# A change to a kernel

A Trainium2 kernel in raw Bass. Each change is traced through the code before it is run; then its result is given, and at the end why.

## The inputs

From the reference program:

~~~python
kernel_name = 'mk_hybrid_d4_jaxref_r8_8521d3'
~~~

The reference program's inputs, by name, type and shape:

~~~text
L0_attn_a_X: float32 [8, 512, 128]
L0_attn_a_Wq: float32 [128, 128]
L0_attn_a_Wv: float32 [128, 128]
L0_attn_a_q_norm_w: float32 [16, 8]
L0_attn_a_v_norm_w: float32 [16, 8]
L0_attn_b_Wq: float32 [128, 128]
L0_attn_b_Wk: float32 [128, 128]
L0_attn_b_Wv: float32 [128, 128]
L0_ffn_gate_w: float32 [8, 128]
L0_ffn_expert_bias: float32 [8]
L0_ffn_w_up: float32 [8, 512, 128]
L0_ffn_w_down: float32 [8, 128, 512]
L1_attn_a_Wqkv: float32 [128, 384]
L1_attn_a_bqkv: float32 [384]
L1_attn_a_Wout: float32 [128, 128]
L1_attn_a_bout: float32 [128]
L1_attn_b_Wk: float32 [128, 128]
L1_attn_b_Wq: float32 [128, 128]
L1_attn_b_Wv: float32 [128, 128]
L1_ffn_Wg: float32 [128, 8]
L1_ffn_bg: float32 [8]
L1_ffn_W1: float32 [8, 128, 512]
L1_ffn_b1: float32 [8, 512]
L1_ffn_W2: float32 [8, 512, 128]
L1_ffn_b2: float32 [8, 128]
L2_attn_a_Wq: float32 [128, 128]
L2_attn_a_bq: float32 [128]
L2_attn_a_Wk: float32 [128, 128]
L2_attn_a_bk: float32 [128]
L2_attn_a_Wv: float32 [128, 128]
L2_attn_a_bv: float32 [128]
L2_attn_a_Wo: float32 [128, 128]
L2_attn_a_bo: float32 [128]
L2_attn_b_w_qkv: float32 [128, 384]
L2_attn_b_w_proj: float32 [128, 128]
L2_attn_b_b_proj: float32 [128]
L2_attn_b_ln_gamma: float32 [128]
L2_attn_b_ln_beta: float32 [128]
L2_ffn_w_gate: float32 [352, 128]
L2_ffn_w_up: float32 [352, 128]
L2_ffn_w_down: float32 [128, 352]
L3_attn_a_qkv_w: float32 [384, 128]
L3_attn_a_qkv_b: float32 [384]
L3_attn_a_proj_w: float32 [128, 128]
L3_attn_a_proj_b: float32 [128]
L3_attn_b_w_norm_in: float32 [128]
L3_attn_b_w_norm_out: float32 [128]
L3_attn_b_router_w1: float32 [128, 64]
L3_attn_b_router_w2: float32 [64, 3]
L3_attn_b_router_b2: float32 [3]
L3_attn_b_ttt_w1: float32 [128, 32]
L3_attn_b_ttt_b1: float32 [32]
L3_attn_b_ttt_w2: float32 [32, 32]
L3_attn_b_ttt_b2: float32 [32]
L3_attn_b_lambdas: float32 [8]
L3_attn_b_slr_wq1: float32 [128, 32]
L3_attn_b_slr_wq2: float32 [128, 32]
L3_attn_b_slr_wk1: float32 [128, 32]
L3_attn_b_slr_wk2: float32 [128, 32]
L3_attn_b_slr_wv: float32 [128, 32]
L3_attn_b_slr_wo: float32 [32, 128]
L3_attn_b_slr_lam: float32 []
L3_attn_b_landmarks: float32 [64, 128]
L3_attn_b_mix_w: float32 [256, 128]
L3_attn_b_bus_compress: float32 [128, 128]
L3_attn_b_bus_expand: float32 [128, 128]
L3_attn_b_bus_publish: float32 [128, 128]
L3_ffn_w_gate: float32 [352, 128]
L3_ffn_w_up: float32 [352, 128]
L3_ffn_w_down: float32 [128, 352]
~~~

## The kernel

This version passes the check below. Parts that the changes do not touch are left out, as marked.

~~~python
import math
from contextlib import ExitStack
import numpy as np
import concourse.bass as bass
from concourse import mybir
FP32 = mybir.dt.float32
BF16 = mybir.dt.bfloat16
I32 = mybir.dt.int32
U32 = mybir.dt.uint32
ALU = mybir.AluOpType
ACT = mybir.ActivationFunctionType
AX = mybir.AxisListType
B, S, D = 8, 512, 128
# ... lines 14 to 16 left out
H, HD = 16, 8
PAIRS = H // 2
# ... lines 19 to 29 left out
class Signal:
    def __init__(self, sem):
        self.sem, self.base, self.per = sem, PRIME, 0
    def begin(self, per):
        self.per = per
# ... lines 35 to 38 left out
    def upto(self, n):
        return self.base + n
    def end(self, rounds):
        self.base += rounds * self.per
class Chain:
    def __init__(self, signal, eng, i, passed=None):
        self.s, self.eng, self.i, self.k, self.passed = signal, eng, i, 0, passed
    def link(self, ins):
        self.k += 1
        ins.then_inc(self.s.sem, 1)
        self.eng.wait_ge(self.s.sem, self.s.at(self.i, self.k))
        if self.passed is not None:
            self.eng.sem_inc(self.passed, 1)
    def close(self):
        assert self.k <= self.s.per, (self.k, self.s.per)
        if self.s.per > self.k:
            self.eng.sem_inc(self.s.sem, self.s.per - self.k)
class Core:
# ... lines 57 to 62 left out
    def begin(self, **per):
        out = []
        for name, n in per.items():
            s = self.signals[name]
            s.begin(n)
            out.append(s)
        return out
    def end(self, rounds, signals):
        for s in signals:
            s.end(rounds)
SIGNALS = [
# ... lines 74 to 80 stand in the diff
    "state_used", "sum_ready", "pool_ready", "xq_ready", "xqT_in_psum", "mul_done",
    "decayed", "repeated", "silu_ready", "route_in_psum", "route_max", "route_exp", "route_ready",
    "land_max", "land_exp", "mixed_ready", "output_ready", "mean_in_psum",
]
def token_view(ap):
    return ap.rearrange("b (t p) d -> p (b t) d", p=P)
LATER = {"l0f_up": "room_up", "l0f_down": "room_down", "l1f_up": "room_up", "l1f_down": "room_down"}
def load_stage(core, dram):
    nc = core.nc
    core.pool_passed = core.ctx.enter_context(nc.semaphore("pool_passed"))
    core.w = {}
    core.X = core.sb("X", [P, NT, D])
    core.XN = core.sb("XN", [P, NT, D])
    core.XNT = core.sb("XNT", [P, NT * P])
    core.identf = core.sb("identf", [P, P])
    core.identb = core.sb("identb", [P, P], BF16)
    core.mask_qk = core.sb("mask_qk", [P, P], BF16)
    core.mask_kq = core.sb("mask_kq", [P, P], BF16)
    core.half_ident = core.sb("half_ident", [P, 2, P], BF16)
    core.half_qk = core.sb("half_qk", [P, 2, P], BF16)
    core.ones_rows = core.sb("ones_rows", [24, S], BF16)
    core.keep_kq = core.sb("keep_kq", [P, P])
    core.ones = core.sb("ones", [P, P])
    core.iota8 = core.sb("iota8", [P, 8])
    core.minus_half = core.sb("minus_half", [P, 8])
    core.w_inT = core.sb("w_inT", [P, 2 * HID])
    core.w_outT = core.sb("w_outT", [P, 3, D])
    core.G = core.sb("G", [P, NT, 8])
    core.room_up = core.sb("room_up", [P, 8, S])
    core.room_down = core.sb("room_down", [P, 8, TB, D])
    core.loads2 = core.ctx.enter_context(nc.semaphore("weights2_loaded"))
    core.work_base = None
    made = core.ctx.enter_context(nc.semaphore("constants_made"))
    done = core.ctx.enter_context(nc.semaphore("x_loaded"))
    core.loads = core.ctx.enter_context(nc.semaphore("weights_loaded"))
    core.dram, core.loads2_count = dram, 0
    dram_now = {name: src for name, src in dram.items() if name not in LATER}
    core.loads_pending = 16 * (len(dram_now) - 1)
    for name, src in dram_now.items():
        if name != "X":
            core.w[name] = core.sb(name, [P if n == 0 else x for n, x in enumerate(src.shape)])
    with nc.Block() as block:
        @block.sync
        def _(sp):
            sp.dma_start(core.X[:, :, :], token_view(dram["X"])).then_inc(done, 16)
            for name, src in dram_now.items():
                if name != "X":
                    dst = core.w[name][tuple(slice(0, x) for x in src.shape)]
                    sp.dma_start(dst, src).then_inc(core.loads, 16)
            sp.wait_ge(done, 16)
# ... lines 131 to 135 left out
        def _(pool):
# ... lines 137 to 156 left out
            pool.memset(core.ones_rows[:, :], 1.0).then_inc(made, 1)
# ... lines 158 to 166 left out
def store_stage(core, out):
    nc = core.nc
    stored = core.ctx.enter_context(nc.semaphore("stored"))
    with nc.Block() as block:
        @block.sync
        def _(sp):
            sp.dma_start(token_view(out), core.X[:, :, :]).then_inc(stored, 16)
            sp.wait_ge(stored, 16)
def norm_stage(core, name):
    nc = core.nc
    with ExitStack() as ctx:
# ... lines 178 to 184 left out
        sig = core.begin(dve_step=16, stats_ready=2, rstd_ready=2, norm_ready=2, normT_in_psum=2,
# ... lines 186 to 188 left out
        if core.loads_pending:
            pending, core.loads_pending = core.loads_pending, 0
            @block.sync
            def _(sp):
                sp.wait_ge(core.loads, pending)
# ... lines 194 to 236 left out
    core.end(R, sig)
Q_ROWS = ((0, 8, 24), (16, 40), (32,))
K_ROWS = ((0, 16, 32), (8, 40), (24,))
STACK = 48
M_ROW = 48
def heads_attention_stage(core, name, w, wo=None, bo=None, qk_bias=None, v_bias=None, rope=None, eps=0.0,
                          out_norm=None, grouped=False):
    nc = core.nc
    scale = 1.0 if grouped else 1.0 / math.sqrt(HD)
    causal = not grouped
# ... lines 247 to 250 left out
    NC = len(k_chunks)
    L = 2 * NC
    QUADS = 4
    STEPS = QUADS * L
    ALL = B * STEPS
    width = [sum(S - first_q[k] for k in c) for c in k_chunks]
# ... lines 257 to 263 stand in the diff
        def psum(n, shape, dt=FP32):
            return ctx.enter_context(nc.psum_tensor(f"{name}_{n}", shape, dt))
        room = [core.room_up[:, :, :].rearrange("p a b -> p (a b)").bitcast(BF16),
                core.room_down[:, :, :, :].rearrange("p a b c -> p (a b c)").bitcast(BF16)]
        qs, ks = [[part[:, u * PAIRS * S:(u + 1) * PAIRS * S].rearrange("p (c s) -> p c s", s=S) for u in range(2)]
                  for part in room]
        turn = [[sb(f"{n}_turn{k}", [P, S]) for k in range(2)] for n in "qk"]
        piece = [[sb(f"{n}_piece{k}", [P, S], BF16) for k in range(3)] for n in "qk"]
        v_row = [sb(f"v1_{u}", [P, TB, VROW]) for u in range(2)]
        v1 = [x[:, :, 0:H * VW].rearrange("p t (h c) -> p t h c", c=VW) for x in v_row]
        E = sb("E", [P, 4 * (sum(width[0:3]))])
# ... lines 275 to 285 left out
        y = sb("y", [P, TB, D])
        if normed:
            stats = sb("stats", [P, TB, 6])
            mv = sb("mv", [P, TB, 2])
            var = sb("var", [P, TB])
# ... lines 291 to 309 stand in the diff
        started = own.enter_context(nc.semaphore(f"{name}_started"))
        if grouped:
            flat_stored = own.enter_context(nc.semaphore(f"{name}_flat_stored"))
            regrouped = [own.enter_context(nc.semaphore(f"{name}_{n}_regrouped")) for n in "qk"]
        block = ctx.enter_context(nc.Block())
        def steps():
            for T in range(-2 * STEPS, ALL + L + 3):
                yield T, T // STEPS, T // L % QUADS, T % L
        def spare_uses(b, g, l):
            if g == 0:
                if 0 <= b + 2 < B:
                    if l == 0:
                        yield "q", b + 2
                    if l == 1 and rope is not None:
# ... lines 324 to 328 left out
                if l == 4 and 0 <= b + 2 < B and rope is not None:
# ... lines 330 to 343 left out
        use = {}
        for T, b, g, l in steps():
            for what in spare_uses(b, g, l):
                use[what] = len(use)
        def in_spare(eng, what, n):
            eng.wait_ge(spare_ready.sem, spare_ready.upto(use[what, n] + 1))
# ... lines 350 to 370 stand in the diff
                for hh in range(2):
                    sp.dma_start(qs[b % 2][64 * hh + M_ROW:64 * hh + M_ROW + 3, 4 * half:4 * half + 4, :],
# ... lines 373 to 410 stand in the diff
                    for hh in range(2):
                        r = slice(64 * hh, 64 * hh + M_ROW + 3)
                        mm = pe.matmul(ps_t[:, hh, off:off + n], ks[b % 2][r, j, kt * P:(kt + 1) * P],
                                       qs[b % 2][r, j, first_q[kt]:S], start=True, stop=True)
                    off += n
                mm.then_inc(scoresT_ready.sem, 1)
            def scores(n):
                b, g, l = n // STEPS, n // L % QUADS, n % L
                c, p = l // 2, l % 2
# ... lines 420 to 426 stand in the diff
                    for hh in range(2):
                        r = slice(64 * hh, 64 * hh + STACK)
                        mm = pe.matmul(ps[:, hh, off:off + keys[qt]], qs[b % 2][r, j, qt * P:(qt + 1) * P],
                                       ks[b % 2][r, j, 0:keys[qt]], start=True, stop=not causal, skip_group_check=True)
                    if causal:
                        for h in range(2):
                            for hh in range(2):
                                r = slice(64 * hh, 64 * hh + 64)
                                mm = pe.matmul(ps[:, hh, off + P * qt:off + P * (qt + 1)], core.half_ident[r, h, :],
                                               core.half_qk[r, h, :], start=False, stop=(h == 1), skip_group_check=True)
                    off += keys[qt]
                mm.then_inc(scores_ready.sem, 1)
            def values(n):
                G, c = n // NC, n % NC
                b, g = G // QUADS, G % QUADS
                pe.wait_ge(probs_ready.sem, probs_ready.upto(2 * n + 2))
                if causal:
                    pe.wait_ge(probs_kept.sem, probs_kept.upto(2 * n + 2))
                if c == 0:
                    pe.wait_ge(pv_read.sem, pv_read.upto(G))
                    if g == 0:
                        pe.wait_ge(spare_read.sem, spare_read.upto(use["v", b] + 1))
# ... lines 449 to 458 left out
            def spare(what, n):
                pe.wait_ge(spare_read.sem, spare_read.upto(use[what, n]))
                if what in ("q", "q_swapped", "k", "k_swapped"):
                    k = ("q", "q_swapped", "k", "k_swapped").index(what) if rope is not None else "qk".index(what)
                    mm = pe.matmul(ps_x[:, :], w[:, k * P:(k + 1) * P], core.XNT[:, n * S:(n + 1) * S], start=True, stop=True)
                elif what == "v":
                    k = 4 if rope is not None else 2
# ... lines 466 to 468 left out
                elif what == "max":
                    pe.wait_ge(max_ready.sem, max_ready.upto(n + 1))
# ... lines 471 to 473 left out
                elif what == "back":
                    pe.wait_ge(pv_read.sem, pv_read.upto(n + 1))
                    for t in range(TB):
                        mm = pe.transpose(ps_x[:, t * P:(t + 1) * P], oT[:, t * P:(t + 1) * P], core.identf[:, :])
                elif what == "attnT":
                    for t in range(TB):
                        mm = pe.transpose(ps_x[:, t * P:(t + 1) * P], ao[:, t, :], core.identf[:, :])
                else:
                    for t in range(TB):
                        mm = pe.matmul(ps_x[:, t * P:(t + 1) * P], aoT[:, t * P:(t + 1) * P], wo[:, :], start=True, stop=True)
                mm.then_inc(spare_ready.sem, 1)
# ... lines 485 to 492 stand in the diff
                    spare(what, n)
        @block.scalar
        def _(act):
            act.wait_ge(started, 2)
            def exponentials(T, b, g, l):
                c, p = l // 2, l % 2
                n = T // 2
                act.wait_ge(scoresT_ready.sem, scoresT_ready.upto(T + 1))
                if n >= 3:
                    act.wait_ge(pv_ready.sem, pv_ready.upto(n - 2))
                act.activation(probs(n % 3, c, 0)[:, 2 * p:2 * p + 2, :], ps_t[:, :, 0:width[c]],
                               ACT.Exp, scale=scale).then_inc(probs_ready.sem, 1)
            def read_group(G):
                act.wait_ge(pv_ready.sem, pv_ready.upto(NC * (G + 1)))
                if G > 0:
                    in_spare(act, "back", G - 1)
                act.activation(oT[:, :], ps_v[:, :], ACT.Copy).then_inc(pv_read.sem, 1)
            def read_projection(what, n):
                a = "qk".index(what)
# ... lines 512 to 523 stand in the diff
                    exponentials(T, b, g, l)
                if g == 0 and rope is None and 0 <= b + 2 < B and l in (0, 2):
                    read_projection("qk"[l // 2], b + 2)
                if g == 1 and l == 0 and projected and 0 <= b - 1 < B:
                    in_spare(act, "attnT", b - 1)
                    act.activation(aoT[:, :], ps_x[:, :], ACT.Copy).then_inc(spare_read.sem, 1)
                if g == 1 and l == 3 and 0 <= b < B or g == 3 and l == 2 and 0 <= b + 1 < B:
# ... lines 531 to 534 left out
                    act.activation(mT[:, :], ps_xb[0:24, 0:S], ACT.Copy).then_inc(spare_read.sem, 1)
                if l == 2 and 0 <= QUADS * b + g - 1 < QUADS * B:
                    read_group(QUADS * b + g - 1)
                if g == 1 and l == 5 and v_bias is None and 0 <= b + 1 < B:
                    n = b + 1
                    in_spare(act, "v", n)
                    if n >= 2:
                        act.wait_ge(pv_ready.sem, pv_ready.upto((n - 1) * QUADS * NC))
                    if grouped:
                        for i in range(4):
                            for j in range(4):
                                src = ps_x[32 * i:32 * i + 32, :].rearrange("p (t k j d) -> p k t j d", t=4, k=4, j=4)[:, :, :, j, :]
                                dst = v1[n % 2][32 * j:32 * j + 32, :, i::4, 0:HD]
                                a = act.activation(dst, src, ACT.Copy)
                    else:
                        a = act.activation(v1[n % 2][:, :, :, 0:HD], ps_x[:, :].rearrange("p (t h d) -> p t h d", t=TB, d=HD), ACT.Copy)
                    a.then_inc(spare_read.sem, 1)
        @block.gpsimd
        def _(pool):
# ... lines 554 to 556 left out
            def keep(T, b, g, l):
                c, p = l // 2, l % 2
                pool.wait_ge(probs_ready.sem, probs_ready.upto(T + 1))
                e = probs(T // 2 % 3, c, 0)[:, 2 * p:2 * p + 2, :]
                off = 0
                for kt in k_chunks[c]:
                    here = e[:, :, off:off + P]
                    kept = pool.affine_select(out=here, in_=here, compare_op=ALU.is_ge, fill=0.0, base=0,
# ... lines 565 to 596 stand in the diff
                x = core.XN[:, n * TB:(n + 1) * TB, :]
                pool.tensor_tensor(x, x, over_tokens(bo[:, :]), ALU.add).then_inc(bias_added.sem, 1)
            def finish_output(n):
                x = (core.XN if grouped else core.X)[:, n * TB:(n + 1) * TB, :]
                if normed or grouped:
                    pool.wait_ge(out_ready.sem, out_ready.upto(n + 1))
                else:
                    pool.wait_ge(spare_read.sem, spare_read.upto(use["out", n] + 1))
                if normed:
                    for k, op in enumerate((ALU.mult, ALU.add)):
                        ch.link(pool.tensor_tensor(y[:, :, :], y[:, :, :], over_tokens(out_norm[:, k * D:(k + 1) * D]), op))
                pool.tensor_tensor(x, x, y[:, :, :], ALU.add).then_inc(out_read.sem, 1)
            for T, b, g, l in steps():
# ... lines 610 to 617 stand in the diff
                if g == 3 and l == 0 and normed and 0 <= b < B:
                    add_bias(b)
                if g == 3 and l == 3 and 0 <= b - 1 < B:
                    finish_output(b - 1)
            if normed:
                pool.wait_ge(stats_ready.sem, stats_ready.upto(B))
                pool.tensor_tensor(rstd[:, :], var[:, :], core.minus_half[:, 0:TB], ALU.pow).then_inc(rstd_ready.sem, 1)
            finish_output(B - 1)
            pool_step.per = ch.k
        @block.vector
        def _(dve):
            ch = Chain(dve_step, dve, 0)
            def maxima(n):
                b, g, l = n // STEPS, n // L % QUADS, n % L
                c, j = l // 2, 2 * g + l % 2
                dve.wait_ge(scores_ready.sem, scores_ready.upto(n + 1))
# ... lines 634 to 637 left out
                e.then_inc(scores_read.sem, 1)
            def split_maxima(n):
                b, half = n // 2, n % 2
                dve.wait_ge(scores_read.sem, scores_read.upto(b * STEPS + (2 * half + 2) * L))
                if n >= 1:
                    in_spare(dve, "max", n - 1)
                src = negm[:, :, :, 4 * half:4 * half + 4]
                for k in range(3):
                    place = m_piece[:, :, :, k, :]
                    e = dve.tensor_copy(place, src)
                    if k == 2:
                        e.then_inc(max_ready.sem, 1)
                        break
                    ch.link(e)
                    dst = (m_rest, m_tmp)[k][:, :, :, :]
                    ch.link(dve.tensor_tensor(dst, src, place, ALU.subtract))
                    src = dst
            def rotate(what, n):
# ... lines 656 to 669 stand in the diff
                pv = ps_x[:, :].rearrange("p (t h c) -> p t h c", t=TB, c=32)
                if eps:
                    ch.link(dve.tensor_scalar(den[:, :, :], pv[:, :, :, HD], eps, None, ALU.add))
                    ch.link(dve.reciprocal(rec[:, :, :], den[:, :, :]))
                else:
                    ch.link(dve.reciprocal(rec[:, :, :], pv[:, :, :, HD]))
                r = rec[:, :, :].rearrange("p t (h a) -> p t h a", a=1).broadcast_to([P, TB, 4, HD])
# ... lines 677 to 679 left out
                dve.tensor_tensor(ao[:, :, c:c + 32].rearrange("p t (h d) -> p t h d", d=HD),
                                  pv[:, :, :, 0:HD], r, ALU.mult).then_inc(spare_read.sem, 1)
            def ungroup(n):
                dve.wait_ge(spare_read.sem, spare_read.upto(use["back", QUADS * n + 3] + 1))
                if n >= 1:
                    dve.wait_ge(out_read.sem, out_read.upto(n))
                for i in range(4):
                    for j in range(4):
                        src = ao[:, :, :].rearrange("p k (t i d) -> p t k i d", t=4, i=4)[32 * j:32 * j + 32, :, :, i, :]
                        dst = y[:, :, :].rearrange("p t (k j d) -> p t k j d", k=4, j=4)[32 * i:32 * i + 32, :, :, j, :]
                        e = dve.tensor_copy(dst, src)
                e.then_inc(out_ready.sem, 1)
            def add_output(n):
                in_spare(dve, "out", n)
                po = ps_x[:, :].rearrange("p (t d) -> p t d", t=TB)
                if n >= 1:
                    dve.wait_ge(out_read.sem, out_read.upto(n))
                if not normed:
                    dve.tensor_tensor(y[:, :, :], po, bo[:, :].rearrange("p (a d) -> p a d", a=1).broadcast_to([P, TB, D]),
                                      ALU.add).then_inc(spare_read.sem, 1)
                    return
                dve.wait_ge(bias_added.sem, bias_added.upto(n + 1))
                dve.tensor_tensor(y[:, :, :], core.XN[:, n * TB:(n + 1) * TB, :], po, ALU.add).then_inc(spare_read.sem, 1)
                dve.wait_ge(spare_read.sem, spare_read.upto(use["out", n] + 1))
# ... lines 704 to 710 left out
            def normalise(n):
                dve.wait_ge(rstd_ready.sem, rstd_ready.upto(n + 1))
                for t in range(TB):
                    e = dve.tensor_scalar(y[:, t, :], y[:, t, :], mv[:, t, 0:1], rstd[:, t:t + 1], ALU.subtract, ALU.mult)
                e.then_inc(out_ready.sem, 1)
            for T, b, g, l in steps():
                if 0 <= T + 3 * L < ALL:
                    maxima(T + 3 * L)
                if l == 4 and 0 <= QUADS * b + g - 1 < QUADS * B:
                    weighted(QUADS * b + g - 1)
                if g == 0 and 0 <= b + 2 < B:
                    if rope is not None and l in (0, 1, 2, 5):
# ... lines 723 to 728 stand in the diff
                    split_maxima(2 * b + 1)
                if g == 1 and l == 2 and projected and 0 <= b - 1 < B:
                    add_output(b - 1)
                if g == 1 and l == 5 and v_bias is not None and 0 <= b + 1 < B:
                    n = b + 1
                    in_spare(dve, "v", n)
                    if n >= 2:
                        dve.wait_ge(pv_ready.sem, pv_ready.upto((n - 1) * QUADS * NC))
                    dve.tensor_tensor(v1[n % 2][:, :, :, 0:HD], ps_x[:, :].rearrange("p (t h d) -> p t h d", t=TB, d=HD),
                                      v_bias[:, :].rearrange("p (a h d) -> p a h d", a=1, d=HD).broadcast_to([P, TB, H, HD]),
                                      ALU.add).then_inc(spare_read.sem, 1)
                if g == 2 and l == L - 1 and 0 <= b + 1 < B:
                    split_maxima(2 * (b + 1))
                if g == 3 and l == 0 and normed and 0 <= b - 1 < B:
                    normalise(b - 1)
            if normed:
                normalise(B - 1)
            dve_step.per = ch.k
# ... lines 747 to 753 stand in the diff
    stats_ready.per = rstd_ready.per = B * normed
    out_ready.per = B * (normed or grouped)
    out_read.per = B
    core.end(1, sig)
def batch_norm_stage(core, name):
    nc = core.nc
    with ExitStack() as ctx:
# ... lines 761 to 774 left out
        sig = core.begin(dve_step=12, stats_ready=1, out_ready=1, sum_ready=1, rstd_ready=1)
        dve_step, stats_ready, out_ready, sum_ready, rstd_ready = sig
        made = ctx.enter_context(nc.semaphore(f"{name}_made"))
# ... lines 778 to 814 left out
def single_head_attention_stage(core, name, w):
    nc = core.nc
    scale = 1.0 / math.sqrt(D)
    with ExitStack() as ctx:
# ... lines 819 to 836 left out
        sig = core.begin(dve_step=32, xT_ready=1, proj_in_psum=1, proj_read=2, qv_ready=1, scores_ready=TB, max_ready=TB,
# ... lines 838 to 848 left out
        def _(pe):
            with pe.Fori(0, B) as i:
# ... lines 851 to 857 left out
                for qt in range(TB):
# ... lines 859 to 861 left out
                    pe.matmul(ps_s[qt % 2][:, qt * P:n], core.identb[:, :], core.mask_qk[:, :],
                              start=False, stop=True, skip_group_check=True).then_inc(scores_ready.sem, 1)
# ... lines 864 to 875 left out
        def _(act):
            with act.Fori(0, B) as i:
                act.wait_ge(proj_in_psum.sem, proj_in_psum.at(i, 0))
                act.activation(xT[:, :], core.XNT[:, bass.ds(i * S, S)], ACT.Copy).then_inc(xT_ready.sem, 1)
                act.wait_ge(scores_ready.sem, scores_ready.at(i, 0))
# ... lines 881 to 883 left out
                for qt in range(TB):
                    n = P * (qt + 1)
                    act.wait_ge(max_ready.sem, max_ready.at(i, qt + 1))
# ... lines 887 to 890 left out
        def _(dve):
            with dve.Fori(0, B) as i:
# ... lines 893 to 899 left out
                for qt in range(TB):
                    dve.wait_ge(scores_ready.sem, scores_ready.at(i, qt + 1))
                    ch.link(dve.tensor_reduce(m[:, qt:qt + 1], ps_s[qt % 2][:, 0:P * (qt + 1)], AX.X, ALU.max, negate=True))
                    dve.tensor_scalar(negm[:, qt:qt + 1], m[:, qt:qt + 1], scale, None, ALU.mult).then_inc(max_ready.sem, 1)
# ... lines 904 to 916 left out
def linear_attention_stage(core, name, w, norm_w, head_mask, block_mask):
    nc = core.nc
    with ExitStack() as ctx:
# ... lines 920 to 940 left out
        sig = core.begin(dve_step=16, xT_ready=1, proj_in_psum=1, stats_ready=1, rstd_ready=1, qv_ready=1,
# ... lines 942 to 947 left out
        def _(pe):
            with pe.Fori(0, B) as i:
# ... lines 950 to 961 left out
                def scores(h):
                    r = slice(32 * (h // 4), 32 * (h // 4) + 32)
                    pe.wait_ge(scores_read.sem, scores_read.at(i, h - NA + 1))
                    for t in range(TB):
                        mm = pe.matmul(ps_s[h % NA][:, t, :], xT[r, t * P:(t + 1) * P], qTm[r, h % 4, t * P:(t + 1) * P],
                                       start=True, stop=True)
                    mm.then_inc(scores_ready.sem, 1)
# ... lines 969 to 975 left out
                for h in range(H):
                    if h + NA - 1 < H:
                        scores(h + NA - 1)
                    pe.wait_ge(scores_read.sem, scores_read.at(i, h + 1))
# ... lines 980 to 1000 left out
        def _(dve):
            with dve.Fori(0, B) as i:
# ... lines 1003 to 1008 left out
                dve.tensor_scalar(ms[:, :, :], ms[:, :, :], 1.0 / HD, 1e-8, ALU.mult, ALU.add).then_inc(stats_ready.sem, 1)
# ... lines 1010 to 1020 left out
                for h in range(H):
                    dve.wait_ge(scores_ready.sem, scores_ready.at(i, h + 1))
                    dve.wait_ge(pv_ready.sem, pv_ready.at(i, h - NA + 1))
                    dve.tensor_tensor(A[:, h % NA, :, :], ps_s[h % NA][:, :, :], keep, ALU.mult).then_inc(scores_read.sem, 1)
                dve.wait_ge(pv_ready.sem, pv_ready.at(i, H))
# ... lines 1026 to 1031 left out
def batch_attention_stage(core, name, w, bias, wo, bo):
# ... lines 1033 to 1035 left out
    with ExitStack() as ctx:
# ... lines 1037 to 1041 left out
        qkv = sb("qkv", [P, B, 3 * D])
# ... lines 1043 to 1055 left out
        sig = core.begin(dve_step=32, xT_ready=1, proj_in_psum=B, proj_read=B, gate_ready=1, exp_ready=1,
# ... lines 1057 to 1079 left out
        def _(act):
            with act.Fori(0, TB) as i:
# ... lines 1082 to 1084 left out
                act.wait_ge(scores_ready.sem, scores_ready.at(i, 1))
# ... lines 1086 to 1091 left out
        def _(dve):
            with dve.Fori(0, TB) as i:
                ch = Chain(dve_step, dve, i)
                dve.memset(sc[:, :, :, :], NEG)
                for b in range(B):
                    dve.wait_ge(proj_in_psum.sem, proj_in_psum.at(i, b + 1))
                    dve.tensor_tensor(qkv[:, b, :], ps_p[b % 4][:, :], bias[:, :], ALU.add).then_inc(proj_read.sem, 1)
                dve.wait_ge(proj_read.sem, proj_read.at(i, B))
                qk = qkv[:, :, 0:2 * D].rearrange("p b (h d) -> p b h d", d=HD)
# ... lines 1101 to 1115 left out
                dve.tensor_tensor(sc[:, :, :, :], sc[:, :, :, :],
                                  top[:, :, :].rearrange("p b (h a) -> p b h a", a=1).broadcast_to([P, B, H, B]),
                                  ALU.subtract).then_inc(scores_ready.sem, 1)
# ... lines 1119 to 1141 left out
def mixer_stage(core, name, w, meanT):
# ... lines 1143 to 1146 left out
    with ExitStack() as ctx:
# ... lines 1148 to 1194 left out
        sig = core.begin(dve_step=48, stats_ready=2, rstd_ready=2, norm_ready=1, normT_in_psum=1, normT_ready=1,
                         decayed=1, repeated=1, proj_in_psum=1, proj_read=2, qv_ready=1, silu_ready=1,
                         route_in_psum=1, route_max=1, route_exp=1, route_ready=1, land_max=1, land_exp=1,
                         scores_ready=8, max_ready=8, probs_ready=8, attn_ready=TB, attnT_in_psum=TB, attnT_ready=TB,
# ... lines 1199 to 1203 left out
        started = ctx.enter_context(nc.semaphore(f"{name}_started"))
        block = ctx.enter_context(nc.Block())
        @block.tensor
        def _(pe):
            with pe.Fori(0, B) as i:
# ... lines 1209 to 1230 left out
                for qt in range(TB):
                    for a in range(2):
                        n = 2 * qt + a
                        pe.wait_ge(probs_ready.sem, probs_ready.at(i, n - 1))
                        pe.matmul(ps_s[a][:, :], qT[DH * a:DH * a + DH, qt * P:(qt + 1) * P], kT[DH * a:DH * a + DH, :],
                                  start=True, stop=True).then_inc(scores_ready.sem, 1)
# ... lines 1237 to 1255 left out
        def _(act):
            act.wait_ge(started, 1)
            with act.Fori(0, B) as i:
# ... lines 1259 to 1275 left out
                for qt in range(TB):
                    for a in range(2):
                        n = 2 * qt + a
                        act.wait_ge(max_ready.sem, max_ready.at(i, n + 1))
# ... lines 1280 to 1295 left out
        def _(dve):
# ... lines 1297 to 1309 left out
            with dve.Fori(0, B) as i:
# ... lines 1311 to 1347 left out
                for qt in range(TB):
                    for a in range(2):
                        n = 2 * qt + a
                        dve.wait_ge(scores_ready.sem, scores_ready.at(i, n + 1))
                        ch.link(dve.tensor_reduce(m[:, n:n + 1], ps_s[a][:, :], AX.X, ALU.max, negate=True))
                        dve.tensor_scalar(negm[:, n:n + 1], m[:, n:n + 1], scale, None, ALU.mult).then_inc(max_ready.sem, 1)
# ... lines 1354 to 1371 left out
def bus_stage(core, name, w, meanT):
    nc = core.nc
    with ExitStack() as ctx:
# ... lines 1375 to 1382 left out
        in_psum = ctx.enter_context(nc.semaphore(f"{name}_in_psum"))
        copied = ctx.enter_context(nc.semaphore(f"{name}_copied"))
# ... lines 1385 to 1406 left out
def gates_stage(core, name, w, bias, top2, b2=None):
    nc = core.nc
    NE = 8
    with ExitStack() as ctx:
# ... lines 1411 to 1429 left out
        sig = core.begin(dve_step=32, xT_ready=1, proj_in_psum=1, proj_read=1, gate_ready=1, exp_ready=int(top2),
# ... lines 1431 to 1515 left out
def experts_stage(core, name, up, down, b1=None, out_norm=False):
    nc = core.nc
    NE, NC = 8, 4
    with ExitStack() as ctx:
# ... lines 1520 to 1530 left out
        sig = core.begin(dve_step=64, up_ready=NE * NC, act_ready=NE * NC, down_ready=NE, down_read=NE,
# ... lines 1532 to 1610 left out
def expert_weights_stage(core, layer):
    with core.nc.Block() as block:
        @block.sync
        def _(sp):
            for name, room in ((f"{layer}_up", core.room_up), (f"{layer}_down", core.room_down)):
                core.w[name] = room
                src = core.dram[name]
                sp.dma_start(room[tuple(slice(0, x) for x in src.shape)], src).then_inc(core.loads2, 16)
# ... lines 1619 to 1635 left out
def quantize(ch, dve, out, x, v, power, scale, inv):
    rows, blocks = scale.shape
    def wide(s):
        return s.rearrange("p (n a) -> p n a", a=1).broadcast_to([rows, blocks, BLOCK])
    ch.link(dve.tensor_reduce(scale, x, AX.X, ALU.max, apply_absolute_value=True))
# ... lines 1641 to 1649 left out
def quantized_weights_stage(core, name, w_in, w_out):
# ... lines 1651 to 1653 left out
    with ExitStack() as ctx:
# ... lines 1655 to 1664 left out
        sig = core.begin(dve_step=32, quant_ready=2, quantT_in_psum=1)
# ... lines 1666 to 1692 left out
def quantized_ffn_stage(core, name):
# ... lines 1694 to 1696 left out
    with ExitStack() as ctx:
# ... lines 1698 to 1710 left out
        ps_x = ctx.enter_context(nc.psum_tensor(f"{name}_ps_x", [P, S], FP32))
# ... lines 1712 to 1714 left out
        sig = core.begin(dve_step=32, xq_ready=1, xqT_in_psum=1, xT_ready=1, up_ready=TB, act_ready=TB, mul_done=TB,
# ... lines 1716 to 1817 left out
def attention_program(nc, dram, out, stages):
    with ExitStack() as ctx:
        core = Core(nc, ctx)
        for name in SIGNALS:
            core.signals[name] = Signal(ctx.enter_context(nc.semaphore(name)))
# ... lines 1823 to 1860 left out
def whole(stage, *args):
    return lambda core: stage(core, *args)
STAGES = [
# ... lines 1864 to 1878 left out
    whole(layer3_ffn, "l3fb", False),
]
def rope_table():
    pos = np.arange(S, dtype=np.float32)
    inv = (1.0 / np.float32(10000.0) ** (np.arange(0, HD, 2, dtype=np.float32) / np.float32(HD))).astype(np.float32)
    ang = (pos[:, None] * inv[None, :]).astype(np.float32)
    cos, sin = np.cos(ang), np.sin(ang)
    table = np.stack([np.repeat(cos, 2, axis=1), np.stack([-sin, sin], -1).reshape(S, HD)], 1)
    return table.astype(np.float32)
def lay_out(a):
    c = np.ascontiguousarray
    w = {}
    def put(name, x):
        w[name] = c(x)
    def row(x):
        return np.broadcast_to(c(x).reshape(1, -1), (P, x.size))
    put("X", a["L0_attn_a_X"])
    hh, half, d, c4 = np.meshgrid(np.arange(2), np.arange(2), np.arange(HD), np.arange(4), indexing="ij")
    head = 2 * (4 * half + c4) + hh
    order, swapped = (head * HD + d).reshape(-1), (head * HD + (d ^ 1)).reshape(-1)
    put("rope", rope_table()[:, :, order % HD].transpose(2, 1, 0))
    def rotated(w3, b3, name):
        put(f"{name}_w", np.concatenate([w3[0][:, order], w3[0][:, swapped], w3[1][:, order], w3[1][:, swapped], w3[2]], 1))
        put(f"{name}_qk_bias", np.stack([b3[0][order], b3[0][swapped], b3[1][order], b3[1][swapped]], 1))
        put(f"{name}_v_bias", row(b3[2]))
    put("rope_batch", np.broadcast_to(rope_table()[None, :B], (P, B, 2, HD)))
    put("l0a_w", np.concatenate([a["L0_attn_a_Wq"].T, a["L0_attn_a_Wv"].T], 1))
    put("l0a_norm_w", row(np.stack([a["L0_attn_a_q_norm_w"], a["L0_attn_a_v_norm_w"]])))
# ... lines 1907 to 1913 stand in the diff
    put("l0f_down", a["L0_ffn_w_down"].reshape(8, D, 4, P).transpose(3, 0, 2, 1))
    put("l1a_w", a["L1_attn_a_Wqkv"])
    put("l1a_bias", row(a["L1_attn_a_bqkv"]))
    put("l1a_wo", a["L1_attn_a_Wout"])
    put("l1a_bo", row(a["L1_attn_a_bout"]))
    put("l1b_w", np.concatenate([a[f"L1_attn_b_W{n}"] for n in "qkv"], 1))
# ... lines 1920 to 1922 left out
    put("l1f_b1", a["L1_ffn_b1"].reshape(8, 4, P).transpose(2, 0, 1))
    put("l1f_down", a["L1_ffn_W2"].reshape(8, 4, P, D).transpose(2, 0, 1, 3))
    put("l1f_b2", a["L1_ffn_b2"])
    rotated([a[f"L2_attn_a_W{n}"].T for n in "qkv"], [a[f"L2_attn_a_b{n}"] for n in "qkv"], "l2a")
    put("l2a_wo", a["L2_attn_a_Wo"].T)
    put("l2a_bo", row(a["L2_attn_a_bo"]))
    wq, wk, wv = np.split(a["L2_attn_b_w_qkv"], 3, axis=1)
    put("l2b_w", np.concatenate([wq[:, order], wk[:, order], wv], 1))
    put("l2b_wo", a["L2_attn_b_w_proj"])
    put("l2b_bo", row(a["L2_attn_b_b_proj"]))
    put("l2b_gb", row(np.stack([a["L2_attn_b_ln_gamma"], a["L2_attn_b_ln_beta"]])))
    for n in "23":
        put(f"l{n}f_in", np.concatenate([a[f"L{n}_ffn_w_gate"], a[f"L{n}_ffn_w_up"]], 0)
            .reshape(8, 88, D).transpose(1, 0, 2))
        put(f"l{n}f_out", a[f"L{n}_ffn_w_down"])
    rotated(np.split(a["L3_attn_a_qkv_w"].T, 3, axis=1), np.split(a["L3_attn_a_qkv_b"], 3), "l3a")
    put("l3a_wo", a["L3_attn_a_proj_w"].T)
    put("l3a_bo", row(a["L3_attn_a_proj_b"]))
    put("l3b_norm_w", row(np.stack([a["L3_attn_b_w_norm_in"], a["L3_attn_b_w_norm_out"]])))
# ... lines 1942 to 1952 left out
def kernel(**inputs):
# ... lines 1954 to 1957 left out
    for name, x in lay_out({k: np.asarray(v) for k, v in inputs.items()}).items():
        arrays[f"in_{name}"] = x
        dram[name] = nc.dram_tensor(f"in_{name}", x.shape, FP32, kind="ExternalInput").ap()
# ... lines 1961 to 1964 left out
~~~

## The check

Each version is built for the chip and then run in the instruction-level simulator with its race detector on. The run must end, and the outputs must be finite and agree with the reference within bounds. A version can fail by a data race, a semaphore race, a deadlock, NaN or inf, wrong values, a read of memory that it has not written, or a refusal by the build. The simulator fills memory that was never written with NaN and refuses most reads of bytes that still belong to an earlier tile. The race detector takes semaphore waits and drains, with what follows from them, as order. Queue order serves between TensorE's matmuls and transposes, except in the row-tile case below; on another engine it does not order a compute instruction's write after an earlier compute instruction's read, whatever the distance. It also counts as data races, when nothing orders them, two engines on one PSUM bank and 32-partition quadrant, reads included; two matmuls from different row tiles of one tiling mode into one bank and quadrant; and two Pool instructions in which different Q7 cores both read or both write the same 16 partitions, the cores being counted from each operand's start partition. A wait on an engine's compute instruction covers its earlier compute instructions. Most reads of SBUF or PSUM bytes last written under another tensor's name are refused, padding included.

## Change 1, to the kernel above

~~~diff
--- before.py
+++ after.py
@@ -74,7 +74,7 @@
     "dve_step", "act_step", "pool_step", "stats_ready", "rstd_ready", "norm_ready", "normT_in_psum",
     "normT_ready", "xT_ready", "proj_in_psum", "proj_read", "rotated", "k_ready", "qv_ready",
     "qkT_in_psum", "qkT_ready", "scores_ready", "scores_read", "probs_kept", "spare_ready", "spare_read", "first_piece",
-    "pieces_ready", "bias_added", "max_ready", "q2T_in_psum", "q2T_ready",
+    "q_pieces_ready", "k_pieces_ready", "bias_added", "max_ready", "q2T_in_psum", "q2T_ready",
     "scoresT_ready", "probs_ready", "pv_ready", "pv_read", "pvT_ready", "pvT_read", "attn_ready", "attnT_in_psum",
     "attnT_ready", "out_ready", "out_read", "up_ready", "act_ready", "down_ready", "down_read",
     "gate_ready", "exp_ready", "quant_ready", "quantT_in_psum", "quantT_ready", "state_ready",
@@ -257,7 +257,7 @@
     VW = HD + 1
     VROW = H * VW + 32 - VW
     projected, normed = wo is not None, out_norm is not None
-    COPIES = 16 * 2 * sum(len(rows) for rows in Q_ROWS + K_ROWS)
+    PLACES = sum(len(rows) for rows in Q_ROWS)
     with ExitStack() as ctx:
         def sb(n, shape, dt=FP32):
             return ctx.enter_context(nc.sbuf_tensor(f"{name}_{n}", shape, dt))
@@ -291,19 +291,22 @@
             rstd = sb("rstd", [P, TB])
         if grouped:
             flat = [sb(f"{n}_flat", [P, S]) for n in "qk"]
-            scratch = nc.dram_tensor(f"{name}_scratch", [2, H, HD, 16, 32], FP32).ap()
+            scratch = nc.dram_tensor(f"{name}_scratch", [2, H, HD * 16, 32], FP32).ap()
+        stack = nc.dram_tensor(f"{name}_stack", [2, 4, STACK, 4, S], BF16).ap()
         ps_s = [psum(f"ps_s{n}", [P, 2, S]) for n in range(2)]
         ps_t = psum("ps_t", [P, 2, S])
         ps_v = psum("ps_v", [P, S])
         ps_x = psum("ps_x", [P, S])
         ps_xb = ps_x[:, :].bitcast(BF16)
-        sig = core.begin(spare_ready=1, spare_read=1, first_piece=1, pieces_ready=1, scores_ready=1, scores_read=1,
+        sig = core.begin(spare_ready=1, spare_read=1, first_piece=1, q_pieces_ready=1, k_pieces_ready=1, scores_ready=1, scores_read=1,
                          max_ready=1, scoresT_ready=1, probs_ready=1, probs_kept=1, pv_ready=1, pv_read=1,
                          bias_added=1, stats_ready=1, rstd_ready=1, out_ready=1, out_read=1, dve_step=1, pool_step=1)
-        (spare_ready, spare_read, first_piece, pieces_ready, scores_ready, scores_read, max_ready, scoresT_ready,
+        (spare_ready, spare_read, first_piece, q_pieces_ready, k_pieces_ready, scores_ready, scores_read, max_ready, scoresT_ready,
          probs_ready, probs_kept, pv_ready, pv_read, bias_added, stats_ready, rstd_ready, out_ready, out_read,
          dve_step, pool_step) = sig
+        pieces_ready = (q_pieces_ready, k_pieces_ready)
         own = core.ctx
+        pieces_stored = [own.enter_context(nc.semaphore(f"{name}_{n}_pieces_stored")) for n in "qk"]
         stack_ready = [own.enter_context(nc.semaphore(f"{name}_stack_ready{n}")) for n in range(2)]
         max_placed = [own.enter_context(nc.semaphore(f"{name}_max_placed{n}")) for n in range(2)]
         ones_placed = own.enter_context(nc.semaphore(f"{name}_ones_placed"))
@@ -350,21 +353,49 @@
         def probs(slot, c, hh0):
             lo = 4 * (sum(width[0:c]) if causal else slot * S)
             return E[:, lo:lo + 4 * width[c]].rearrange("p (h n) -> p h n", h=4)
+        def split(eng, ch, n, a, k):
+            t0, t1 = turn[a][0][:, :], turn[a][1][:, :]
+            p0, p1, p2 = [x[:, :] for x in piece[a]]
+            whole = rope is not None or grouped
+            if k == 0 and rope is not None:
+                eng.wait_ge(spare_read.sem, spare_read.upto(use["qk"[a] + "_swapped", n] + 1))
+                ch.link(eng.tensor_tensor(t0, t0, t1, ALU.add))
+            if k == 1:
+                if grouped:
+                    eng.wait_ge(regrouped[a], 64 * (n + 1))
+                elif rope is None:
+                    eng.wait_ge(spare_read.sem, spare_read.upto(use["qk"[a], n] + 1))
+                if n >= 1:
+                    eng.wait_ge(pieces_stored[a], 16 * PLACES * n)
+                if whole:
+                    ch.link(eng.tensor_copy(p0, t0))
+            if k == 2 and whole:
+                ch.link(eng.tensor_tensor(t1, t0, p0, ALU.subtract))
+            if k == 3:
+                ch.link(eng.tensor_copy(p1, t1))
+            if k == 4:
+                ch.link(eng.tensor_tensor(t0, t1, p1, ALU.subtract))
+            if k == 5:
+                eng.tensor_copy(p2, t0).then_inc(pieces_ready[a].sem, 1)
         @block.sync
         def _(sp):
-            for u in range(2):
-                for hh in range(2):
-                    sp.dma_start(ks[u][64 * hh + M_ROW:64 * hh + M_ROW + 3, :, :], core.ones_rows[:, :]).then_inc(ones_placed, 16)
+            def store_pieces(n, a):
+                sp.wait_ge(pieces_ready[a].sem, pieces_ready[a].upto(n + 1))
+                if n >= 1:
+                    for half in range(2):
+                        sp.wait_ge(stack_ready[half], 64 * n)
+                for part, rows in zip(piece[a], (Q_ROWS, K_ROWS)[a]):
+                    for r in rows:
+                        sp.dma_start(stack[a, :, r:r + HD].rearrange("b r c s -> b (r c) s"), part[:, :]).then_inc(pieces_stored[a], 16)
             def place_stack(n, half):
-                sp.wait_ge(pieces_ready.sem, pieces_ready.upto(2 * (n + 1)))
+                for a in range(2):
+                    sp.wait_ge(pieces_stored[a], 16 * PLACES * (n + 1))
                 if n >= 2:
                     sp.wait_ge(scoresT_ready.sem, scoresT_ready.upto((n - 2) * STEPS + (2 * half + 2) * L))
-                for dst, src, places in ((qs[n % 2], piece[0], Q_ROWS), (ks[n % 2], piece[1], K_ROWS)):
-                    for part, rows in zip(src, places):
-                        for r in rows:
-                            for hh in range(2):
-                                sp.dma_start(dst[64 * hh + r:64 * hh + r + HD, 4 * half:4 * half + 4, :],
-                                             part[64 * hh + 32 * half:64 * hh + 32 * half + 32, :]).then_inc(stack_ready[half], 16)
+                for a, dst in enumerate((qs[n % 2], ks[n % 2])):
+                    for hh in range(2):
+                        sp.dma_start(dst[64 * hh:64 * hh + STACK, 4 * half:4 * half + 4, :],
+                                     stack[a, 2 * hh + half]).then_inc(stack_ready[half], 16)
             def place_max(n):
                 b, half = n // 2, n % 2
                 sp.wait_ge(spare_read.sem, spare_read.upto(use["max", n] + 1))
@@ -373,38 +404,44 @@
                                  mT[12 * hh:12 * hh + 12, :]).then_inc(max_placed[half], 16)
             def regroup(n, a):
                 sp.wait_ge(spare_read.sem, spare_read.upto(use["qk"[a], n] + 1))
-                for h in range(H):
-                    sp.dma_start(scratch[a, h].rearrange("d c t -> c d t"), flat[a][:, 32 * h:32 * h + 32]).then_inc(flat_stored, 16)
-                sp.wait_ge(flat_stored, 256 * (2 * n + a + 1))
+                sp.dma_start(scratch[a].rearrange("g f t -> f g t"), flat[a][:, :]).then_inc(flat_stored, 16)
+                sp.wait_ge(flat_stored, 16 * (2 * n + a + 1))
                 if n >= 1:
-                    sp.wait_ge(pieces_ready.sem, pieces_ready.upto(2 * n))
+                    sp.wait_ge(pieces_ready[a].sem, pieces_ready[a].upto(n))
                 for hh in range(2):
                     for half in range(2):
                         lo = 64 * hh + 32 * half
                         g0 = 8 * half + hh
                         sp.dma_start(turn[a][0][lo:lo + 32, :],
-                                     scratch[a, g0:g0 + 7:2].rearrange("g d c t -> d g (c t)")).then_inc(regrouped[a], 16)
+                                     scratch[a, g0:g0 + 7:2].rearrange("g (d c) t -> d g (c t)", d=HD)).then_inc(regrouped[a], 16)
             for T, b, g, l in steps():
                 if g == 0 and l == 0 and 0 <= b + 1 < B:
                     place_stack(b + 1, 1)
                 if grouped and g == 0 and 0 <= b + 2 < B and l in (1, 3):
                     regroup(b + 2, l // 2)
+                if T == -L:
+                    for u in range(2):
+                        for hh in range(2):
+                            sp.dma_start(ks[u][64 * hh + M_ROW:64 * hh + M_ROW + 3, :, :], core.ones_rows[:, :]).then_inc(ones_placed, 16)
                 if g == 1 and l == 3 and 0 <= b < B:
                     place_max(2 * b + 1)
-                if g == 3 and l == 0 and 0 <= b + 2 < B:
-                    place_stack(b + 2, 0)
+                if g == 2 and l in (0, 4) and 0 <= b + 2 < B:
+                    store_pieces(b + 2, l // 4)
                 if g == 3 and l == 2 and 0 <= b + 1 < B:
                     place_max(2 * (b + 1))
+                if g == 3 and l == 3 and 0 <= b + 2 < B:
+                    place_stack(b + 2, 0)
         @block.tensor
         def _(pe):
             pe.wait_ge(started, 2)
-            pe.wait_ge(ones_placed, 64)
             def scoresT(T, b, g, l):
                 c, p = l // 2, l % 2
                 j = 2 * g + p
                 pe.wait_ge(probs_ready.sem, probs_ready.upto(T))
                 if l == 0 and g % 2 == 0:
                     pe.wait_ge(max_placed[g // 2], 32 * (b + 1))
+                    if b == 0 and g == 0:
+                        pe.wait_ge(ones_placed, 64)
                 off = 0
                 for kt in k_chunks[c]:
                     n = S - first_q[kt]
@@ -420,7 +457,7 @@
                 j = 2 * g + p
                 pe.wait_ge(scores_read.sem, scores_read.upto(n - 1))
                 if l == 0 and g % 2 == 0:
-                    pe.wait_ge(stack_ready[g // 2], COPIES * (b + 1))
+                    pe.wait_ge(stack_ready[g // 2], 64 * (b + 1))
                 off = 0
                 ps = ps_s[n % 2]
                 for qt in q_chunks[c]:
@@ -485,8 +522,9 @@
             for T, b, g, l in steps():
                 if 0 <= T < ALL:
                     scoresT(T, b, g, l)
-                if 0 <= T + 3 * L < ALL:
+                if T % 2 == 0 and 0 <= T + 3 * L < ALL:
                     scores(T + 3 * L)
+                    scores(T + 3 * L + 1)
                 if T % 2 == 1 and 0 <= T - 3 < ALL:
                     values((T - 3) // 2)
                 for what, n in spare_uses(b, g, l):
@@ -512,12 +550,11 @@
                 in_spare(act, what, n)
                 if grouped:
                     if n >= 1:
-                        act.wait_ge(flat_stored, 256 * (2 * n - 1 + a))
+                        act.wait_ge(flat_stored, 16 * (2 * n - 1 + a))
                     act.activation(flat[a][:, :], ps_x[:, :], ACT.Copy).then_inc(spare_read.sem, 1)
                 else:
-                    for half in range(2):
-                        if n >= 1:
-                            act.wait_ge(stack_ready[half], COPIES * n)
+                    if n >= 1:
+                        act.wait_ge(pieces_stored[a], 16 * PLACES * n)
                     act.activation(piece[a][0][:, :], ps_x[:, :], ACT.Copy).then_inc(first_piece.sem, 1)
             for T, b, g, l in steps():
                 if 0 <= T < ALL:
@@ -565,32 +602,6 @@
                                               pattern=[[0, 2], [1, P]], channel_multiplier=-1)
                     off += S - first_q[kt]
                 kept.then_inc(probs_kept.sem, 1)
-            def split(n, a, k):
-                t0, t1 = turn[a][0][:, :], turn[a][1][:, :]
-                p0, p1, p2 = [x[:, :] for x in piece[a]]
-                if k == 0 and rope is not None:
-                    pool.wait_ge(spare_read.sem, spare_read.upto(use["qk"[a] + "_swapped", n] + 1))
-                    ch.link(pool.tensor_tensor(t0, t0, t1, ALU.add))
-                if k == 1 and rope is None and not grouped:
-                    pool.wait_ge(spare_read.sem, spare_read.upto(use["qk"[a], n] + 1))
-                if k == 1 and (rope is not None or grouped):
-                    if grouped:
-                        pool.wait_ge(regrouped[a], 64 * (n + 1))
-                    if n >= 1:
-                        pool.wait_ge(stack_ready[0], COPIES * n)
-                        pool.wait_ge(stack_ready[1], COPIES * n)
-                    ch.link(pool.tensor_copy(p0, t0))
-                if k == 2 and (rope is not None or grouped):
-                    ch.link(pool.tensor_tensor(t1, t0, p0, ALU.subtract))
-                if k == 3:
-                    if n >= 1:
-                        pool.wait_ge(stack_ready[0], COPIES * n)
-                        pool.wait_ge(stack_ready[1], COPIES * n)
-                    ch.link(pool.tensor_copy(p1, t1))
-                if k == 4:
-                    ch.link(pool.tensor_tensor(t0, t1, p1, ALU.subtract))
-                if k == 5:
-                    pool.tensor_copy(p2, t0).then_inc(pieces_ready.sem, 1)
             def over_tokens(x):
                 return x.rearrange("p (a d) -> p a d", a=1).broadcast_to([P, TB, D])
             def add_bias(n):
@@ -610,8 +621,8 @@
                 if causal and 0 <= T < ALL:
                     keep(T, b, g, l)
                 k = T % STEPS - 5
-                if 0 <= k < 12 and 0 <= b + 2 < B:
-                    split(b + 2, k // 6, k % 6)
+                if 0 <= k < 12 and 0 <= b + 2 < B and not (b + 2 == 0 and k >= 6):
+                    split(pool, ch, b + 2, k // 6, k % 6)
                 if g == 2 and l == 3 and normed and 0 <= b - 1 < B:
                     pool.wait_ge(stats_ready.sem, stats_ready.upto(b))
                     pool.tensor_tensor(rstd[:, :], var[:, :], core.minus_half[:, 0:TB], ALU.pow).then_inc(rstd_ready.sem, 1)
@@ -656,14 +667,14 @@
                 a, k = "qk".index(what[0]), int("_" in what)
                 in_spare(dve, what, n)
                 if n >= 1:
-                    dve.wait_ge(pieces_ready.sem, pieces_ready.upto(2 * n - 1 + a))
+                    dve.wait_ge(pieces_ready[a].sem, pieces_ready[a].upto(n))
                 dve.scalar_tensor_tensor(turn[a][k][:, :], ps_x[:, :], qk_bias[:, 2 * a + k:2 * a + k + 1], rope[:, k, :],
                                          ALU.add, ALU.mult).then_inc(spare_read.sem, 1)
             def subtract_first(what, n):
                 a = "qk".index(what)
                 dve.wait_ge(first_piece.sem, first_piece.upto(2 * n + a + 1))
                 if n >= 1:
-                    dve.wait_ge(pieces_ready.sem, pieces_ready.upto(2 * n - 1 + a))
+                    dve.wait_ge(pieces_ready[a].sem, pieces_ready[a].upto(n))
                 dve.tensor_tensor(turn[a][1][:, :], ps_x[:, :], piece[a][0][:, :], ALU.subtract).then_inc(spare_read.sem, 1)
             def weighted(G):
                 in_spare(dve, "back", G)
@@ -723,6 +734,9 @@
                         rotate({0: "q", 1: "q_swapped", 2: "k", 5: "k_swapped"}[l], b + 2)
                     if rope is None and not grouped and l in (0, 2):
                         subtract_first("qk"[l // 2], b + 2)
+                if T == -2 * STEPS + L:
+                    for k in range(6):
+                        split(dve, ch, 0, 1, k)
                 if g == 0 and l == 5 and grouped and 0 <= b - 1 < B:
                     ungroup(b - 1)
                 if g == 0 and l == L - 1 and 0 <= b < B:
@@ -747,7 +761,8 @@
     spare_ready.per = spare_read.per = len(use)
     scores_ready.per = scores_read.per = scoresT_ready.per = probs_ready.per = ALL
     probs_kept.per = ALL * causal
-    max_ready.per = pieces_ready.per = 2 * B
+    max_ready.per = 2 * B
+    q_pieces_ready.per = k_pieces_ready.per = B
     first_piece.per = 2 * B * (rope is None and not grouped)
     pv_ready.per, pv_read.per = B * QUADS * NC, B * QUADS
     bias_added.per = B * normed
@@ -1907,7 +1922,8 @@
     ch = np.arange(D)
     put("l0a_masks", np.concatenate([(ch[:, None] // HD) % 4 == np.arange(4)[None, :],
                                      ch[:, None] // HD == ch[None, :] // HD], 1).astype(np.float32))
-    put("l0b_w", np.concatenate([a[f"L0_attn_b_W{n}"].T for n in "qkv"], 1))
+    by_dim = np.arange(D).reshape(H, HD).T.reshape(-1)
+    put("l0b_w", np.concatenate([a["L0_attn_b_Wq"].T[:, by_dim], a["L0_attn_b_Wk"].T[:, by_dim], a["L0_attn_b_Wv"].T], 1))
     put("l0f_gate", a["L0_ffn_gate_w"].T)
     put("l0f_bias", row(a["L0_ffn_expert_bias"]))
     put("l0f_up", a["L0_ffn_w_up"].transpose(2, 0, 1))
~~~

### Trace

1. Hunks in order.
 - SIGNALS: `pieces_ready` becomes `q_pieces_ready` and `k_pieces_ready`.
 - `COPIES` becomes `PLACES` (6).
 - `scratch` reshaped to `[2, H, HD * 16, 32]`; new DRAM `stack` `[2, 4, 48, 4, S]` BF16; signal lists; `pieces_stored` pair.
 - `split` becomes shared, taking an engine and a chain. `store_pieces` is new. `place_stack` loads from `stack`.
 - `regroup` stores with one DMA; the ones rows move to `T == -L`; store and place slots change.
 - PE: the `ones_placed` wait moves to T=0; `stack_ready` thresholds become 64; `scores` is issued in pairs on even T.
 - ACT: `flat_stored` in units of 16; a `pieces_stored` wait.
 - Pool: old `split` removed; the k half of n=0 is skipped.
 - DVE: per-operand waits; it runs the k split of n=0 at `T == -2 * STEPS + L`.
 - `per` values; `l0b_w` column order.

2. Signals. The unpacking order matches `core.begin`: `first_piece, q_pieces_ready, k_pieces_ready, scores_ready`. Each pieces signal is incremented once per n, so B times, matching `q_pieces_ready.per = k_pieces_ready.per = B`. No printed line still uses `COPIES` or the old single semaphore. `whole` inside `split` is a local and hides the module function only there.

3. Does `stack` get the right bytes? `stack[a, :, r:r + HD]` is [4, 8, 4, 512]; merging r (step 4·512) with c (step 512) is regular, giving [4, 32, 512]. Source partition p therefore goes to block p//32, row r+(p%32)//4, column p%4. The old code sent partitions 64hh+32half+(4d+c) to row r+d, column c, and block 2hh+half is exactly that. `stack[a, 2 * hh + half]` is [48, 4, 512], as is the destination slice. Q rows 0, 8, 24, 16, 40, 32 and K rows 0, 16, 32, 8, 40, 24 each tile 0..47, so no unwritten DRAM row is read. Both sides are bf16, so no cast is asked of a sync DMA. Partitions are stepped through dim 0 on the SBUF side.

4. Is the DRAM round trip ordered? The Trainium skill, on DMA, says a DMA reading what another wrote must wait for its full completion count. `store_pieces(n, a)` makes 6 DMAs of 16, so 96; `place_stack` waits `16 * PLACES * (n + 1)` for both operands. Can a later store fill that count early? Store n+1 needs `pieces_ready[a]` at n+2, and the engine making those pieces waits for 96·(n+1) at k==1. No. The reverse hazard, store n+1 overwriting `stack` while place n reads it, meets `sp.wait_ge(stack_ready[half], 64 * n)` on both halves (there with n+1). Each placement adds 2·2·16 = 64, and `place_stack(n, 1)` is issued at b=n-1, g=0, before the next store at g=2. Closed.

5. Piece buffers. With rope or grouped, p0, p1 and p2 are rewritten only after the k==1 wait on `pieces_stored`. Otherwise ACT writes p0 after its own such wait, and p1 and p2 come after the same k==1 wait. The store reads p0 from ACT too: `subtract_first` waits `first_piece`, the splitter waits `spare_read`, and sp waits `pieces_ready`, so the order follows through.

6. Two engines now increment `k_pieces_ready`: DVE for n=0, Pool from n=1. Could Pool's increment meet DVE's target? Pool's split of n=1 waits `pieces_stored[1]` for 96, and those stores follow sp's wait for the first increment. That also orders Pool's rewrite of t0 after DVE's k==5 read. DVE's rotation for n=1 waits `pieces_ready[1]` at one. Closed.

7. DVE's six operations at step -2·STEPS+L. With rope, the rotations of n=0 lie at l = 0, 1, 2, 5 of g=0, so `k_swapped` precedes. Without rope, `subtract_first("k", 0)` was at l=2. With grouping, `regrouped[1]` reaches 64 from four DMAs that sp issues at l=3; nothing sp does before then waits on this DVE code. Among these operations, each write that a later one reads passes through `ch.link`, which waits for completion, so the skill's stale same-engine read cannot occur between them. All tiles are SBUF starting at partition 0. `dve_step.per = ch.k` takes in the extra links.

8. `regroup`. `scratch[a]` as "f g t" is [128, 16, 32] against [128, 512]; the total agrees and the old DMA paired [16, 8, 32] with [128, 32]. Now scratch[g, f, t] = flat[f, 32g+t]. `by_dim` puts channel (c, d) at column 16d+c, so f splits as (d c), which the reload uses; (c t) is contiguous 512. The result lands at partition 4d+g as before. V columns stay. Counts: store (n, a) completes at 16·(2n+a+1). ACT waits 16·(2n-1+a), which is store (n-1, a). Can the new store overwrite scratch that an older reload reads? sp passed `store_pieces(n-1, a)`, whose `pieces_ready` wait follows the reload. Closed.

9. Ones rows. T=-L is b=-1, g=3, l=0. The rows are 48..50 and 112..114 of `ks`, outside the 0..47 and 64..111 that placements write. `scores` reads only `STACK` rows; only `scoresT` reads the extra three. PE waits for all 64 at T=0, b=0, g=0, before the first `scoresT`. sp reaches T=-L after `store_pieces(1, ·)`, which needs only prologue work and both placements of n=0; these were issued at b=-2, g=3 and at b=-1, g=0. No cycle.

10. Placement slots. PE needs `stack_ready[0]` at 64·(b+2) at (b, g=1, l=0), issued by sp at (b-1, g=3, l=3). Half 1 is needed at (b, g=3, l=0), issued at (b, 0, 0). For n≥2 the reuse waits are `(n - 2) * STEPS + (2 * half + 2) * L` of scoresT; a middle trip n=4, half=0 waits for 2·STEPS+2L, done before sp's (2, 3, 3). `scores` of the same old stack lies earlier in PE's queue, so it is covered. `place_max(2(b+1))` now comes before the placement of b+2, but writes the other parity's rows, whose reuse an earlier placement already waited for. The last placement is n=B-1.

11. Paired `scores`. At even T PE issues T+3L and T+3L+1. The second waits `scores_read.upto(n - 1)`, so maxima up to T+3L-1, which DVE issues first in step T-1. DVE must thus have finished step T-2. The printed DVE consumers match PE work of the same or an earlier step: k_swapped, at DVE l=5, appears on the PE side at l=4. Some `spare_uses` lines are left out, so a two-step lag cannot be wholly excluded from print. Starting T=-3L is even and ALL is even, so no score is dropped or doubled. The stack wait falls on l=0, always even. PSUM: score n enters `ps_s[n % 2]` only after maximum n-2 has read it; ordered.

12. sp could stall PE through `store_pieces` waiting on Pool. For L=6, Pool finishes k at step 16 (g=2, l=4), needing probabilities up to that T. PE at g=2, l=0 needs `place_max(2b+1)`, which sp issued at g=1, l=3. The next item PE needs from sp comes after that, for b+1. No cycle.

13. Nothing found breaks the change. The riskiest new access is the DRAM `stack` read in `place_stack`, closed by `sp.wait_ge(pieces_stored[a], 16 * PLACES * (n + 1))` and its reverse by the `stack_ready` waits in `store_pieces`. The remaining doubt is the paired scores against hidden spare slots. The forecast is a pass.

Verdict before the run: it passes the check (chance of passing: 83 in 100).

### Result

The version passed the check. It also gave the right result on a Trainium2 chip.

## Why change 1 passed

A near version deadlocked:

~~~text
DeadlockException: Deadlock detected!
simulate(): machine quiescent with 22 timeline(s) still parked — deadlock:
  core 0 I-2242: parked on SemWait { wait: SyncWait { sync_type: semaphore, id: 120, ant_name: Some("spare_read"), wait_mode: sem_ge_imm, wait_value: Some(11), wait_reg: None }, receive_overhead_ns: 0 }
  core 0 I-2637: parked on SemWait { wait: SyncWait { sync_type: semaphore, id: 120, ant_name: Some("spare_read"), wait_mode: sem_ge_imm, wait_value: Some(11), wait_reg: None }, receive_overhead_ns: 29 }
[cut]
~~~

From that version to this one:

~~~diff
--- before.py
+++ after.py
@@ -551,5 +551,5 @@
                 if grouped:
                     if n >= 1:
-                        act.wait_ge(flat_stored, 256 * (2 * n - 1 + a))
+                        act.wait_ge(flat_stored, 16 * (2 * n - 1 + a))
                     act.activation(flat[a][:, :], ps_x[:, :], ACT.Copy).then_inc(spare_read.sem, 1)
                 else:
~~~

The easiest place to break was the unit of `flat_stored` in the grouped stage. `regroup` used to issue one DMA per head, 16 DMAs and 256 counts per operand; it now issues one, `sp.dma_start(scratch[a].rearrange("g f t -> f g t"), flat[a][:, :]).then_inc(flat_stored, 16)`. Store (n, a) therefore completes at 16·(2n+a+1). ACT, before overwriting `flat[a]`, needs store (n-1, a), which is 16·(2n-1+a), exactly what `act.wait_ge(flat_stored, 16 * (2 * n - 1 + a))` asks. sp waits for each store before the next, so no later store fills the count.

The near version kept 256 there. At n=1, a=0 it asks for 256, while only two stores, 32, can have happened. With B=8 all 16 stores together make 256, and the third needs the very activation that waits. ACT stops for ever; its `.then_inc(spare_read.sem, 1)` never comes. The message shows instructions parked on `spare_read` at 11, likely waiters behind that activation; it names neither them nor the ACT wait, and the semaphore's starting value is not printed. The rule comes from the code: a threshold must count the increments really issued.

The skill's DMA page supplies the 16 per completed DMA.

The trace in hindsight. Step 8 decided the matter: "ACT waits 16·(2n-1+a), which is store (n-1, a)" recounts correctly. Step 13 nevertheless ranked `stack` as riskiest, and that ordering also holds by step 4.

Step 7 is false in "DVE's six operations": the loop has six values of k, but only rope runs six instructions; grouped runs five and the remaining case three.

Step 6 is false for rope in "That also orders Pool's rewrite of t0": at k==0 Pool runs `ch.link(eng.tensor_tensor(t0, t0, t1, ALU.add))` before the k==1 wait on `pieces_stored`. There the order comes from DVE's rotation of n=1, which waits for `pieces_ready[1]`, and from Pool's k==0 wait on `spare_read`.

Step 12 took L as 6, and step 11 left the hidden `spare_uses` lines open; both rested on left-out lines. The pass settles the open doubt about a cycle from paired scores for the simulated run, and the right result on the chip was reported separately.

To carry over. When many DMAs on a semaphore are merged into one, recompute every threshold on that semaphore, on all engines, and compare the first waited value with the increments that can precede it.
